# A change to a kernel

A Trainium2 kernel in raw Bass for eight cores. Each change is traced through the code before it is run; then its result is given, and at the end why.

## The inputs

From the reference program:

~~~python
kernel_name = 'mk_adj_preln_d1_adj_r2_ec2c25'
_drawn_inputs = setup_inputs
def setup_inputs(seed: int=0):
    np.random.seed(seed)
    _w = jnp.asarray
    def _rec_inputs():
        import jax
        import jax.numpy as jnp
        _gk = jax.random.key(seed)
        x = 7.22e-05 + 1 * jax.random.normal(jax.random.fold_in(_gk, 1), (32, 256, 1024), jnp.float32)
        _w = (1.0 + jnp.arange(256, dtype=jnp.float32)) ** (-0.5)
        _w = _w / _w.mean()
        _pij = jnp.clip(0.03125 * _w[:, None] * _w[None, :], 0.0, 1.0)
        _a = jax.random.uniform(jax.random.fold_in(_gk, 2), (256, 256)) < _pij
        _a = jnp.logical_or(_a, jnp.swapaxes(_a, -1, -2))
        _a = jnp.logical_or(_a, jnp.eye(256, dtype=bool))
        _af = _a.astype(jnp.float32)
        _af = _af * jax.random.uniform(jax.random.fold_in(_gk, 3), (256, 256), jnp.float32, 0.05, 0.0885215)
        adj = _af
        return (x, adj)
    x, adj = _rec_inputs()
    def _L0_gnn_setup():
        import jax, jax.numpy as jnp
        import numpy as np
        B, S, N = (8, 256, 1024)
        HID = 256
        K = 8
        def _construct_adj(x, k):
            Bn, Sn, Nn = x.shape
            fv = x.mean(axis=1)
            nf = fv / jnp.linalg.norm(fv, axis=1, keepdims=True)
            sim = nf[:, :, None] * nf[:, None, :]
            kk = min(k, Nn - 1)
            _, idx = jax.lax.top_k(sim, kk + 1)
            idx = idx[..., 1:]
            b_ix = jnp.arange(Bn)[:, None, None]
            r_ix = jnp.arange(Nn)[None, :, None]
            adj = jnp.zeros((Bn, Nn, Nn), x.dtype).at[b_ix, r_ix, idx].set(1.0)
            adj = jnp.maximum(adj, jnp.swapaxes(adj, 1, 2))
            d = jnp.arange(Nn)
            adj = adj.at[:, d, d].set(1.0)
            return adj
        def _gc(x, adj, W, b):
            deg = adj.sum(axis=2, keepdims=True)
            deg = jnp.where(deg == 0, jnp.ones_like(deg), deg)
            h = x @ W.T + b
            return jnp.einsum('bij,bjh->bih', adj / deg, h)
        key = jax.random.key(seed)
        k0, k1, k2 = jax.random.split(key, 3)
        x = jax.random.normal(k0, (B, S, N), jnp.float32)
        W1 = jax.random.normal(k1, (HID, S), jnp.float32) * 0.02
        b1 = jnp.zeros((HID,), jnp.float32)
        W2 = jax.random.normal(k2, (S, HID), jnp.float32) * 0.02
        b2 = jnp.zeros((S,), jnp.float32)
        return {'x': x, 'W1': W1, 'b1': b1, 'W2': W2, 'b2': b2}
    _L0_gnn_all = _L0_gnn_setup()
    _L0_gnn_in = {k: v for k, v in _L0_gnn_all.items() if k in ('b1', 'b2')}
    del _L0_gnn_all
    return {'x': x, 'adj': adj, 'L0_gnn_b1': _L0_gnn_in['b1'], 'L0_gnn_b2': _L0_gnn_in['b2']}
def setup_inputs(seed=0):
    import zlib
    import numpy as np
    out = dict(_drawn_inputs(seed))
    spreads = {'L0_gnn_b1': (0.0, 0.403), 'L0_gnn_b2': (0.0, 0.1)}
    factors = {}
    for name, (base, spread) in spreads.items():
        noise = np.random.default_rng([zlib.crc32(name.encode()), seed]).standard_normal(out[name].shape)
        drawn = base * np.exp(spread * noise) if base else spread * noise
        out[name] = jnp.asarray(drawn.astype(out[name].dtype))
    for name, factor in factors.items():
        out[name] = (out[name] * factor).astype(out[name].dtype)
    return out
~~~

## The kernel

This version passes the check below. Parts that the changes do not touch are left out, as marked.

~~~python
import concourse.bass as bass
from concourse import mybir
from contextlib import ExitStack
CORES = 8
def adjacency_gnn_kernel(nc, x, adj, b1, b2, out):
    F32 = mybir.dt.float32
    F16 = mybir.dt.float16
    U32 = mybir.dt.uint32
    I32 = mybir.dt.int32
    ALU = mybir.AluOpType
    ACT = mybir.ActivationFunctionType
    AX = mybir.AxisListType
    B, S, N = x.shape
    P = 128
    KT = S // P
    HALF = 512
    NH = N // HALF
    T = 8
    C = T + 1
    DEG = float(T + 1)
    HS = 1024.0
    EPS = 1e-5
    TINY = 2.0 ** -60
# ... lines 24 to 26 left out
    GROUPS = ((0,), tuple(range(1, B)))
    QUAD = 32
    NQ = P // QUAD
    QW = N // NQ
# ... lines 31 to 34 left out
    with ctx:
        def sb(name, shape, dt=F32):
            return ctx.enter_context(nc.sbuf_tensor(name, shape, dt))
        def sem(name):
            return ctx.enter_context(nc.semaphore(name))
        def sem_per_tile(name):
            return [[sem(f"{name}{n}_{k}") for k in range(KT)] for n in range(B)]
        x_sb = sb("x_sb", [P, B, KT, N])
        h_f32 = sb("h_f32", [P, B, KT, N])
        h_split = sb("h_split", [P, B, 2, KT, N], F16)
        g_f32 = sb("g_f32", [P, B, KT, N])
        g_split = sb("g_split", [P, B, 2, KT, N], F16)
        result = h_f32
        adj_sb = sb("adj_sb", [P, KT, S])
        w_scaled = sb("w_scaled", [P, KT, S])
        w_t32 = sb("w_t32", [P, KT, S])
# ... lines 51 to 61 stand in the diff
        stats = sb("stats", [P, B, KT, NH, 6])
        meanvar = sb("meanvar", [P, B, KT, 2])
        std = sb("std", [P, B, KT])
        nrm = sb("nrm", [P, B, 4, KT])
        rstd = sb("rstd", [P, B, KT])
        nmr = sb("nmr", [P, B, KT])
        g_sum = sb("g_sum", [P, B, KT])
        fv = sb("fv", [P, N + 8])
        fv_rest = sb("fv_rest", [P, N + 8])
        best16 = sb("best16", [P, 2 * T])
        quarter_rest = sb("quarter_rest", [P, QW])
        best64 = sb("best64", [P, 2 * T * NQ + 8])
        best64_rest = sb("best64_rest", [P, 2 * T * NQ + 8])
        best8 = sb("best8", [P, 8])
        best1 = sb("best1", [P, 8])
# ... lines 77 to 83 stand in the diff
        hub_sum = sb("hub_sum", [P, KT, B])
        bq = sb("bq", [P, KT, B, 2])
        gt = sb("gt", [P, KT, B, T])
        gt_sum = sb("gt_sum", [P, KT, B])
        d_sum = sb("d_sum", [P, KT, B])
        q8 = sb("q8", [P, KT, B])
        u2 = sb("u2", [P, B, 2, KT])
        u_split = sb("u_split", [P, B, 2, KT, 1], F16)
        ps_ring = [ctx.enter_context(nc.psum_tensor(f"ps_ring{r}", [P, NH, HALF], F32)) for r in range(RING)]
# ... lines 93 to 103 stand in the diff
                for n in range(B)]
        s_fvset = sem("ranking_buffers_set")
        s_wscale = sem("w_scale_ready")
        s_scales = sem("scales_ready")
        s_wscaled = sem("w_scaled_ready")
        s_whi = sem("w_hi_ready")
        s_chain = sem("dve_chain")
        s_nchain = sem("dve_norm_chain")
# ... lines 112 to 122 left out
        s_csread = sem("colsum_read")
# ... lines 124 to 135 left out
        s_g = sem_per_tile("g_ready")
        s_ghi = sem_per_tile("g_hi_ready")
        s_glo = sem_per_tile("g_lo_ready")
        s_hubset = [sem(f"hub_columns_set{n}") for n in range(B)]
        s_gemm2 = sem("gemm2_done")
        s_xb = sem_per_tile("x_with_bias2_")
        s_o = sem_per_tile("out_ready")
        s_stored = sem("stored")
# ... lines 144 to 149 stand in the diff
        a_h = sem("any_h_ready")
        a_rows = sem("any_rows_ready")
        a_pe = sem("any_psum_filled")
        a_dve = sem("any_psum_read")
        a_stored = sem("any_stored")
        NT = N // P
        UN = KT * NH
        any_x, any_h, any_g = x_sb[:, 0], x_sb[:, 1], x_sb[:, 2]
# ... lines 158 to 163 left out
        any_sum, any_sum1, any_sum2 = fv[0:1, 0:N], fv_rest[0:1, 0:N], g_f32[0:1, 3, 0]
# ... lines 165 to 171 left out
        def read_flag(eng, name):
            eng.wait_ge(s_flag, 1)
            flag = eng.alloc_register("flag_" + name)
            eng.load([flag], flag_int[0:1, 0:1])
            return flag
        def when_flagged(eng, body, flag=None):
            if flag is None:
                flag = read_flag(eng, body.__name__)
            with eng.If_ne(flag, 0):
                for n in range(B):
# ... lines 182 to 194 stand in the diff
        UNIT_OF = {step[:3]: step[3] for step in UNITS}
        GEMM1_ORDER = [step[1:3] for step in PE_ORDER if step[0] in ("gemm1", "gemm1_low", "gemm1_low1")]
        GEMM2_ORDER = [step[1:3] for step in PE_ORDER if step[0] == "gemm2"]
        def unit(kind, n, m):
            return ps_ring[UNIT_OF[kind, n, m]]
        def pieces(n, m):
            halves = [slice(hf * HALF, (hf + 1) * HALF) for hf in range(NH)]
            if (n, m) != GEMM2_ORDER[-1]:
                return halves
            mid = N - HALF // 2
            return halves[:-1] + [slice(N - HALF, mid), slice(mid, N)]
        def pieces_done(n, m):
            return sum(len(pieces(*tile)) for tile in GEMM2_ORDER[:GEMM2_ORDER.index((n, m))])
        SPARE = UNIT_OF["gemm2", B - 2, KT - 1]
        def place(n, m, cols):
            if cols.stop - cols.start < HALF and cols.stop == N:
                return ps_ring[SPARE][:, 0, 0:cols.stop - cols.start]
            start = cols.start % HALF
            return unit("gemm2", n, m)[:, cols.start // HALF, start:start + cols.stop - cols.start]
# ... lines 214 to 218 left out
        def hub_columns(eng, regs, n):
            eng.load(regs, rank_idx[n:n + 1, 0:T])
            return [eng.snap(r, min_val=0, max_val=N - 1) for r in regs]
        def gather(eng, copy, regs, n):
# ... lines 223 to 225 left out
            for t, v in enumerate(hub_columns(eng, regs, n)):
                ins = copy(mv_in[:, :, n, t:t + 1], h_f32[:, n, :, bass.ds(v, 1)])
            ins.then_inc(s_hubs[GROUP_OF[n]], 1)
        block = ctx.enter_context(nc.Block())
        @block.sync
        def _(sp):
            def load(n):
                for k in range(KT):
                    parts = len(x_in[n][k])
                    w = N // parts
# ... lines 236 to 239 left out
            sp.dma_start(adj_sb[:, :, :], adj.rearrange("(m p) s -> p m s", p=P)).then_inc(in_adj, 16)
# ... lines 241 to 243 left out
            for n in range(B):
                for m in range(KT):
                    parts = pieces(n, m)
                    stored = parts if n == B - 1 else [slice(0, N)]
# ... lines 248 to 251 left out
            flag = read_flag(sp, "any_sp")
# ... lines 253 to 255 left out
                    sp.dma_start(any_x[:, k], x[n, k * P:(k + 1) * P, :]).then_inc(a_x, 16)
                sp.wait_ge(a_dve, ITEMS * n + ITEMS)
                for k in range(KT):
                    sp.dma_start(out[n, k * P:(k + 1) * P, :], any_out[:, k]).then_inc(a_stored, 16)
                sp.wait_ge(a_stored, 16 * KT * (n + 1))
            when_flagged(sp, any_sp, flag)
        @block.gpsimd
        def _(pool):
# ... lines 264 to 272 stand in the diff
                pool.tensor_tensor(h_split[:, n, 1, k], h_f32[:, n, k], h_split[:, n, 0, k],
                                   ALU.subtract).then_inc(s_hlo[n][k], 1)
            steps = [0]
            def link(ins):
                steps[0] += 1
                ins.then_inc(s_pchain, 1)
                pool.wait_ge(s_pchain, steps[0])
            def hub_values(n):
                for m in range(KT):
                    pool.wait_ge(s_g[n][m], 1)
                pool.wait_ge(s_excess, GROUP_OF[n] + 1)
                link(pool.tensor_tensor(u2[:, n, 1], g_sum[:, n], d_sum[:, :, n], ALU.add))
                link(pool.tensor_scalar(u2[:, n, 0], u2[:, n, 1], DEG / N, 0.0, ALU.mult, ALU.add))
                link(pool.tensor_copy(u_split[:, n, 0, :, 0], u2[:, n, 0]))
                link(pool.tensor_tensor(u_split[:, n, 1, :, 0], u2[:, n, 0], u_split[:, n, 0, :, 0], ALU.subtract))
            def set_hubs(n):
                columns = hub_columns(pool, regs, n)
                for tiles in ([(m,) for m in range(KT)] if n == 0 else [range(KT)]):
# ... lines 291 to 293 left out
                    ms = slice(tiles[0], tiles[-1] + 1)
                    for v in columns:
                        ins = pool.tensor_copy(g_split[:, n, :, ms, bass.ds(v, 1)], u_split[:, n, :, ms])
                    ins.then_inc(s_hubset[n], len(tiles))
            def add_bias2(n, m):
                pool.wait_ge(in_small, 32)
                pool.wait_ge(s_h[n][m], 1)
                pool.tensor_scalar(x_sb[:, n, m], x_sb[:, n, m], 1.0, b2_t[:, m:m + 1], ALU.mult, ALU.add
                                   ).then_inc(s_xb[n][m], 1)
            regs = [pool.alloc_register(f"pool_hub{t}") for t in range(T)]
# ... lines 304 to 331 stand in the diff
                pool.wait_ge(s_whi, 1)
                pool.tensor_tensor(w_t[:, 1, m], w_t32[:, m], w_t[:, 0, m], ALU.subtract).then_inc(w_ready, 1)
            h_low(1, 0)
            h_low(1, 1)
            h_low(2, 0)
            scales()
            h_low(2, 1)
            h_low(0, 0)
            h_low(0, 1)
            for n in (1, 2):
                gather(pool, pool.tensor_copy, regs, n)
            h_low(3, 0)
            h_low(3, 1)
            for n in range(B):
                hub_values(n)
# ... lines 347 to 366 stand in the diff
                                     ).then_inc(w_ready, 1)
            def colsum_back():
                act.wait_ge(s_best16, 1)
                for q in range(NQ):
                    nc.scalar.activation(fv[0:B, q * QW:(q + 1) * QW], ps_cs[QUAD * q:QUAD * q + B, 0:QW], ACT.Copy
                                         ).then_inc(s_csread, 1)
            def std_dev(n):
                act.wait_ge(s_var, AT[n] + 1)
                nc.scalar.activation(std[:, n], meanvar[:, n, :, 1], ACT.Sqrt, bias=eps_t[:, 0:1],
                                     scale=HS ** -2).then_inc(s_std, 1)
            def h_tiles(n, between=lambda: None):
                act.wait_ge(s_norm, AT[n] + 1)
                for k in range(KT):
                    if (n, k) in H_ON_DVE:
                        continue
                    nc.scalar.activation(h_f32[:, n, k], x_sb[:, n, k], ACT.Relu,
                                         bias=nmr[:, n, k:k + 1], scale=rstd[:, n, k:k + 1],
# ... lines 384 to 386 left out
            def h_tile_sum(n, k):
                act.wait_ge(s_h[n][k], 1)
                nc.scalar.activation(g_f32[:, n, k], h_f32[:, n, k], ACT.Copy, accum_out=mv_in[:, k, n, T:C]
                                     ).then_inc(s_hsum, 1)
            def h_high(n, k):
                act.wait_ge(s_h[n][k], 1)
                nc.scalar.activation(h_split[:, n, 0, k], h_f32[:, n, k], ACT.Copy).then_inc(s_hhi[n][k], 1)
# ... lines 394 to 399 left out
            def set_aside(n, ms=range(KT)):
                for m in ms:
                    act.wait_ge(s_gemm1, GEMM1_ORDER.index((n, m)) + 1)
                    nc.scalar.activation(g_f32[:, n, m], unit("gemm1", n, m)[:, :, :].rearrange("p a n -> p (a n)"),
                                         ACT.Copy).then_inc(s_aside[n][m], 1)
# ... lines 405 to 411 left out
            def g_tiles(n, ms=range(KT)):
                act.wait_ge(s_bias1, GROUP_OF[n] + 1)
                for m in ms:
                    if n in ASIDE:
                        act.wait_ge(s_aside[n][m], 1)
                        product = g_f32[:, n, m]
                    else:
                        act.wait_ge(s_gemm1, GEMM1_ORDER.index((n, m)) + 1)
                        product = unit("gemm1", n, m)[:, :, :].rearrange("p a n -> p (a n)")
                    nc.scalar.activation(g_f32[:, n, m], product, ACT.Relu, bias=bq[:, m, n, 0:1],
                                         scale=sc1[:, m, 0:1], accum_out=g_sum[:, n, m:m + 1]
# ... lines 423 to 428 stand in the diff
            h_high(1, 1)
            h_tiles(2, lambda: std_dev(0))
            h_high(2, 0)
            h_tiles(0, lambda: std_dev(3))
            h_tiles(3)
            h_high(0, 0)
            set_aside(1, (0,))
            colsum_back()
# ... lines 437 to 439 left out
            gather(act, lambda dst, src: nc.scalar.activation(dst, src, ACT.Copy), regs, 0)
# ... lines 441 to 456 left out
            def any_act(n):
                act.wait_ge(a_var, n + 1)
                nc.scalar.activation(std[:, 0], meanvar[:, 0, :, 1], ACT.Sqrt, bias=eps_t[:, 0:1],
                                     scale=HS ** -2).then_inc(a_std, 1)
            when_flagged(act, any_act)
        @block.vector
        def _(dve):
            V = nc.vector
            class Chain:
                def __init__(self, done):
                    self.n = 0
                    self.done = done
                def mark(self, ins):
                    self.n += 1
                    ins.then_inc(self.done, 1)
                def reach(self):
                    dve.wait_ge(self.done, self.n)
                def link(self, ins):
                    self.mark(ins)
                    self.reach()
# ... lines 477 to 482 stand in the diff
            def row_floor():
                cw.reach()
                cw.mark(V.tensor_scalar(st(ROWMAX), st(ROWMAX), TINY, None, ALU.max))
            def row_power():
                cw.reach()
                cw.mark(V.tensor_scalar(st(CPOW).bitcast(I32), st(ROWMAX).bitcast(I32), 0x7F800000, None,
                                       ALU.bitwise_and))
            def row_inverse():
                cw.reach()
                cw.mark(V.reciprocal(st(CINV), st(CPOW)))
            def row_scale():
                cw.reach()
                V.tensor_scalar(st(WSC), st(CINV), 2.0 ** 13, None, ALU.mult).then_inc(s_wscale, 1)
            def bound_bias():
                dve.wait_ge(in_small, 32)
                cw.mark(V.tensor_reduce(setup[:, BND, :].rearrange("p (m o) -> p m o", o=1),
                                       b1_t[:, :].rearrange("p (m o) -> p m o", o=1), AX.X, ALU.max,
                                       apply_absolute_value=True))
            def bound_add():
                cw.reach()
                cw.mark(V.scalar_tensor_tensor(st(BND), st(ROWMAX), 32.0 * S, st(BND), ALU.mult, ALU.add))
            def bound_max():
                cw.reach()
# ... lines 506 to 523 stand in the diff
                c.mark(V.bn_stats(stats[:, n, k, hf], x_sb[:, n, k, hf * HALF:(hf + 1) * HALF]))
            def bn_end(n):
                c.reach()
                for k in range(KT):
                    ins = V.bn_aggr(meanvar[:, n, k], stats[:, n, k].rearrange("p h s -> p (h s)"))
                ins.then_inc(s_var, 1)
            def bn_parts(n):
                return [lambda k=k, hf=hf: bn_part(n, k, hf) for k in range(KT) for hf in range(NH)]
            def bn(n):
                for part in bn_parts(n):
                    part()
                bn_end(n)
            def norm(n, between=()):
                mean, var = meanvar[:, n, :, 0], meanvar[:, n, :, 1]
                y, v, t1, t2 = (nrm[:, n, z] for z in range(4))
                between = list(between) + [lambda: None] * 5
                dve.wait_ge(s_var, AT[n] + 1)
                cn.mark(V.tensor_scalar(v, var, EPS, HS ** -2, ALU.add, ALU.mult))
                between[0]()
                dve.wait_ge(s_std, AT[n] + 1)
                cn.mark(V.reciprocal(y, std[:, n]))
                between[1]()
                cn.reach()
                cn.mark(V.scalar_tensor_tensor(t1, y, -0.5, v, ALU.mult, ALU.mult))
                between[2]()
                cn.reach()
                cn.mark(V.tensor_tensor(t2, t1, y, ALU.mult))
                between[3]()
                cn.reach()
                cn.mark(V.scalar_tensor_tensor(rstd[:, n], t2, 1.5, y, ALU.add, ALU.mult))
                between[4]()
                cn.reach()
                V.scalar_tensor_tensor(nmr[:, n], mean, -1.0, rstd[:, n], ALU.mult, ALU.mult).then_inc(s_norm, 1)
            def h_tile(n, k):
                dve.wait_ge(s_norm, AT[n] + 1)
                c.link(V.tensor_scalar(h_f32[:, n, k], x_sb[:, n, k], rstd[:, n, k:k + 1], nmr[:, n, k:k + 1],
                                       ALU.mult, ALU.add))
# ... lines 561 to 564 left out
            def rank():
                rows = slice(0, B)
                last = QUAD * (NQ - 1) + B
                dve.wait_ge(s_cs, B)
                c.link(V.max(best16[0:last, 0:T], ps_cs[0:last, 0:QW]))
                V.match_replace(quarter_rest[0:last, :], best16[0:last, 0:T], ps_cs[0:last, 0:QW], -1.0
                                ).then_inc(s_best16, 1)
                dve.wait_ge(s_best16, 1)
                c.link(V.max(best16[0:last, T:2 * T], quarter_rest[0:last, :]))
                dve.wait_ge(s_fvset, 3)
                for q in range(NQ):
                    c.mark(V.tensor_copy(best64[rows, 2 * T * q:2 * T * (q + 1)],
                                         best16[QUAD * q:QUAD * q + B, :]))
                c.reach()
                c.link(V.max(best8[rows, :], best64[rows, :]))
                c.link(V.tensor_copy(best1[rows, 0:1], best8[rows, 0:1]))
                c.mark(V.match_replace(best64_rest[rows, :], best1[rows, :], best64[rows, :], -1.0))
                dve.wait_ge(s_csread, NQ)
                c.mark(V.match_replace(fv_rest[rows, :], best1[rows, :], fv[rows, :], -1.0))
                dve.wait_ge(s_chain, c.n - 1)
# ... lines 585 to 593 stand in the diff
                dve.wait_ge(s_h[n][m], 1)
                V.tensor_scalar(x_sb[:, n, m], x_sb[:, n, m], b2_t[:, m:m + 1], None, ALU.add
                                ).then_inc(s_xb[n][m], 1)
            def span(g):
                return slice(GROUPS[g][0], GROUPS[g][-1] + 1)
            def bias1_chain(g):
                i = span(g)
                dve.wait_ge(s_scales, 1)
                dve.wait_ge(s_mv1, g + 1)
                V.tensor_reduce(hub_sum[:, :, i], mv1[:, :, i, 0:T], AX.X, ALU.add).then_inc(s_hubsum, 1)
                V.tensor_copy(mv_sum[:, :, i], mv1[:, :, i]).then_inc(s_mvread, 1)
                dve.wait_ge(s_hubsum, g + 1)
                for m in range(KT):
                    ins = V.tensor_scalar(bq[:, m, i, 0], hub_sum[:, m, i], sc1[:, m, 0:1], b1p[:, m, 0:1],
                                          ALU.mult, ALU.add)
                ins.then_inc(s_bias1, 1)
                for m in range(KT):
                    if m == 0:
                        dve.wait_ge(s_mvread, g + 1)
                    ins = V.tensor_scalar(bq[:, m, i, 1], mv_sum[:, m, i, T], sc1[:, m, 1:2], b1p[:, m, 1:2],
                                          ALU.mult, ALU.add)
                ins.then_inc(s_q, 1)
                dve.wait_ge(s_q, g + 1)
                V.tensor_scalar(q8[:, :, i], bq[:, :, i, 1], 0.0, float(T), ALU.max, ALU.mult).then_inc(s_q8, 1)
            def hub_excess(g):
                i = span(g)
                dve.wait_ge(s_bias1, g + 1)
                for m in range(KT):
                    for n in GROUPS[g]:
                        ins = V.tensor_scalar(gt[:, m, n], mv_sum[:, m, n, 0:T], sc1[:, m, 0:1], bq[:, m, n, 0:1],
                                              ALU.mult, ALU.add)
                c.link(ins)
                c.link(V.tensor_scalar(gt[:, :, i, :], gt[:, :, i, :], 0.0, None, ALU.max))
                c.link(V.tensor_reduce(gt_sum[:, :, i], gt[:, :, i, :], AX.X, ALU.add))
                dve.wait_ge(s_q8, g + 1)
                V.tensor_tensor(d_sum[:, :, i], q8[:, :, i], gt_sum[:, :, i], ALU.subtract).then_inc(s_excess, 1)
            def g_high(n, m):
                dve.wait_ge(s_q8, GROUP_OF[n] + 1)
                dve.wait_ge(s_g[n][m], 1)
                V.tensor_scalar(g_split[:, n, 0, m], g_f32[:, n, m], q8[:, m, n:n + 1], None, ALU.add
                                ).then_inc(s_ghi[n][m], 1)
            def g_low(n, ms=range(KT)):
                for m in ms:
                    dve.wait_ge(s_q8, GROUP_OF[n] + 1)
                    dve.wait_ge(s_ghi[n][m], 1)
                    V.scalar_tensor_tensor(g_split[:, n, 1, m], g_f32[:, n, m], q8[:, m, n:n + 1],
                                           g_split[:, n, 0, m], ALU.add, ALU.subtract).then_inc(s_glo[n][m], 1)
            def output(n):
                for m in range(KT):
                    dve.wait_ge(s_xb[n][m], 1)
                    for z, cols in enumerate(pieces(n, m)):
                        dve.wait_ge(s_gemm2, pieces_done(n, m) + z + 1)
# ... lines 646 to 652 stand in the diff
            part = bn_parts(0)
            norm(2, (lambda: (part[0](), part[1]()), bound_bias, part[2], bound_add))
            part[3]()
# ... lines 656 to 671 stand in the diff
            bias1_chain(0)
            hub_excess(0)
            add_bias2(0, 1)
            bias1_chain(1)
            g_low(0, (0,))
# ... lines 677 to 689 stand in the diff
                dve.wait_ge(a_x, 16 * KT * (n + 1))
                c.link(V.memset(any_ones, 1.0))
                c.link(V.tensor_scalar(setup[:, CINV], setup[:, CPOW], 2.0 ** -13, None, ALU.mult))
                for k in range(KT):
                    for hf in range(NH):
                        c.link(V.bn_stats(stats[:, 0, k, hf], any_x[:, k, hf * HALF:(hf + 1) * HALF]))
                    c.link(V.bn_aggr(meanvar[:, 0, k], stats[:, 0, k].rearrange("p h s -> p (h s)")))
                V.tensor_scalar(nrm[:, 0, 1], meanvar[:, 0, :, 1], EPS, HS ** -2, ALU.add, ALU.mult
# ... lines 698 to 701 left out
                c.link(V.reciprocal(y, std[:, 0]))
                c.link(V.scalar_tensor_tensor(t1, y, -0.5, v, ALU.mult, ALU.mult))
                c.link(V.tensor_tensor(t2, t1, y, ALU.mult))
                c.link(V.scalar_tensor_tensor(t1, t2, 1.5, y, ALU.add, ALU.mult))
                c.link(V.tensor_scalar(rstd[:, 0], t1, 1.0 / HS, None, ALU.mult))
                c.link(V.scalar_tensor_tensor(nmr[:, 0], meanvar[:, 0, :, 0], -1.0, rstd[:, 0], ALU.mult, ALU.mult))
                for k in range(KT):
                    c.link(V.tensor_scalar(any_h[:, k], any_x[:, k], rstd[:, 0, k:k + 1], nmr[:, 0, k:k + 1],
                                           ALU.mult, ALU.add))
# ... lines 711 to 714 left out
                def read(ins):
                    ins.then_inc(a_dve, 1)
                def half(t, hf):
                    return t[:, hf * HALF:(hf + 1) * HALF]
                for hf in range(NH):
                    filled(IT_SUM + hf)
                    read(V.tensor_scalar(half(any_sum, hf), any_bank(IT_SUM + hf)[0:1, :], 0.0, None, ALU.add))
# ... lines 722 to 724 left out
                c.link(V.match_replace(fv_rest[0:1, :], best1[0:1, :], fv[0:1, :], -1.0))
                c.link(V.max(hubs8[0:1, :], any_sum1))
                c.link(V.match_replace(any_sum2, hubs8[0:1, :], any_sum1, -1.0))
                c.link(V.tensor_tensor(row_hub, any_sum1, any_sum2, ALU.not_equal))
                c.link(V.tensor_scalar(row_zero, any_sum, 0.0, None, ALU.is_equal))
                c.link(V.tensor_scalar(row_some, row_zero, -1.0, 1.0, ALU.mult, ALU.add))
# ... lines 731 to 735 left out
                for j in range(NT):
                    for hf in range(NH):
# ... lines 738 to 742 left out
                        else:
                            c.link(V.tensor_scalar(dst, any_bank(e), 1.0, None, ALU.min))
                            diag = any_adj[:, j, j * P:(j + 1) * P]
                            read(V.tensor_tensor(diag, diag, ident[:, :], ALU.max))
                for hf in range(NH):
                    filled(IT_DEG + hf)
                    read(V.reciprocal(half(any_rdeg, hf), any_bank(IT_DEG + hf)))
                dve.wait_ge(a_dve, ITEMS * n + IT_DEG + NH)
                for u in range(UN):
# ... lines 752 to 754 left out
                    c.link(V.tensor_tensor(dst, any_bank(IT_G + u), half(any_rdeg, hf), ALU.mult))
                    c.link(V.tensor_scalar(dst, dst, setup[:, CINV, m:m + 1], b1_t[:, m:m + 1], ALU.mult, ALU.add))
# ... lines 757 to 760 left out
                for u in range(UN):
                    m, hf = divmod(u, NH)
                    filled(IT_OUT + u)
                    dst = half(any_out[:, m], hf)
                    c.link(V.tensor_tensor(dst, any_bank(IT_OUT + u), half(any_rdeg, hf), ALU.mult))
                    c.link(V.tensor_scalar(dst, dst, setup[:, CINV, m:m + 1], b2_t[:, m:m + 1], ALU.mult, ALU.add))
                    read(V.tensor_tensor(dst, dst, half(any_x[:, m], hf), ALU.add))
                dve.wait_ge(s_chain, c.n)
            when_flagged(dve, any_dve)
        @block.tensor
# ... lines 771 to 776 stand in the diff
                    for m in range(KT):
                        at = (k * KT + m) * P
                        ins = nc.tensor.transpose(ps_ring[0][:, 0, at:at + P], w_scaled[:, m, k * P:(k + 1) * P],
                                                  ident[:, :])
                ins.then_inc(w_transposed, 1)
            def colsum(n):
                for k in range(KT):
                    pe.wait_ge(s_h[n][k], 1)
                    for q in range(NQ):
                        ins = MM(ps_cs[QUAD * q:QUAD * (q + 1), 0:QW], onehot[:, QUAD - n:2 * QUAD - n],
                                 h_f32[:, n, k, q * QW:(q + 1) * QW],
                                 start=(n == ARRIVAL[0] and k == 0), stop=(n == ARRIVAL[-1] and k == KT - 1))
                ins.then_inc(s_cs, 1)
            HIGH = ((0, 0, 0), (1, 0, 0), (0, 0, 1), (1, 0, 1))
            LOW = ((0, 1, 0), (0, 1, 1))
            def unit_free(kind, n, m):
                at = UNITS.index((kind, n, m, UNIT_OF[kind, n, m]))
                last = [step for step in UNITS[:at] if step[3] == UNIT_OF[kind, n, m]]
                if last:
                    before, bn, bm, _ = last[-1]
# ... lines 797 to 800 left out
            def gemm1(n, m, terms=None, starts=True, ends=True):
# ... lines 802 to 808 left out
                for z, (w, src, ready) in enumerate(products):
                    pe.wait_ge(ready, 1)
                    for hf in range(NH):
                        ins = MM(unit("gemm1", n, m)[:, hf], w[:, m * P:(m + 1) * P],
                                 src[:, hf * HALF:(hf + 1) * HALF], start=starts and z == 0,
                                 stop=ends and z == len(products) - 1)
                if ends:
                    ins.then_inc(s_gemm1, 1)
            def gemm1_high(n, m):
                gemm1(n, m, HIGH, ends=False)
            def gemm1_high0(n, m):
# ... lines 820 to 824 left out
            def gemm1_low0(n, m):
# ... lines 826 to 828 left out
            def gemm2(n, m):
                pe.wait_ge(w_ready, 1 + KT)
                unit_free("gemm2", n, m)
                terms = [(w_t[:, w, k], g_split[:, n, l, k], k)
                         for w, l, k in sorted(HIGH + LOW, key=lambda term: term[2])]
                for cols in pieces(n, m):
                    if cols.stop - cols.start < HALF:
                        pe.wait_ge(s_o[n - 1][KT - 1], NH)
                    for z, (w, src, k) in enumerate(terms):
                        pe.wait_ge(s_hubset[n], k + 1 if n == 0 else KT)
# ... lines 839 to 844 stand in the diff
                    MM(ps_ring[2][:, 0], ident[:, :], x_sb[:, ARRIVAL[0], 0, 0:HALF], start=True, stop=True)
            def matvec(g):
                i = slice(GROUPS[g][0], GROUPS[g][-1] + 1)
                pe.wait_ge(s_hubs[g], len(GROUPS[g]))
                if g > 0:
                    pe.wait_ge(s_mvread, g)
                for n in GROUPS[g]:
                    for k in range(KT):
# ... lines 853 to 855 left out
                for m in range(KT):
                    for k in range(KT):
                        ins = MM(mv1[:, m, i].rearrange("p i j -> p (i j)"),
                                 w_t32[:, k, m * P:(m + 1) * P],
                                 mv_in[:, k, i].rearrange("p i j -> p (i j)"),
                                 start=k == 0, stop=k == KT - 1)
                ins.then_inc(s_mv1, 1)
            for step in PE_ORDER:
# ... lines 864 to 870 stand in the diff
                        pe.wait_ge(a_h, n + 1)
                    else:
                        pe.wait_ge(a_dve, ITEMS * n + e + 1 - BANKS)
                    for z, (lhs, rhs) in enumerate(pairs):
                        ins = MM(any_bank(e)[0:rows, 0:cols], lhs, rhs, start=z == 0, stop=z == len(pairs) - 1)
                    ins.then_inc(a_pe, 1)
                def stage(e):
                    pe.wait_ge(a_dve, ITEMS * n + e)
# ... lines 879 to 886 left out
                for hf in range(NH):
                    item(IT_SUM + hf, [(any_ones[:, 0:1], any_h[:, k, hf * HALF:(hf + 1) * HALF])
                                       for k in range(KT)], rows=1)
# ... lines 890 to 923 left out
~~~

## The check

Each version is built for the chip and then run in the instruction-level simulator with its race detector on. The run must end, and the outputs must be finite and agree with the reference within bounds. A version can fail by a data race, a semaphore race, a deadlock, NaN or inf, wrong values, a read of memory that it has not written, or a refusal by the build. The simulator fills memory that was never written with NaN and refuses most reads of bytes that still belong to an earlier tile. The race detector takes semaphore waits and drains, with what follows from them, as order. Queue order serves between TensorE's matmuls and transposes, except in the row-tile case below; on another engine it does not order a compute instruction's write after an earlier compute instruction's read, whatever the distance. It also counts as data races, when nothing orders them, two engines on one PSUM bank and 32-partition quadrant, reads included; two matmuls from different row tiles of one tiling mode into one bank and quadrant; and two Pool instructions in which different Q7 cores both read or both write the same 16 partitions, the cores being counted from each operand's start partition. A wait on an engine's compute instruction covers its earlier compute instructions. Most reads of SBUF or PSUM bytes last written under another tensor's name are refused, padding included.

## Change 1, to the kernel above

~~~diff
--- before.py
+++ after.py
@@ -51,11 +51,17 @@
         w_t = sb("w_t", [P, 2, KT, S], F16)
         ident = sb("ident", [P, P])
         onehot = sb("onehot", [P, 2 * 32])
+        ramp = sb("ramp", [P, QUAD])
+        ramp_t = sb("ramp_t", [P, QUAD])
+        ones = sb("ones", [1, P])
+        rows_used = sb("rows_used", [P, 1])
+        scratch = sb("scratch", [P, 1])
+        bound_row = sb("bound_row", [1, 4])
         eps_t = sb("eps_t", [P, 1])
         b1_t = sb("b1_t", [P, KT])
         b2_t = sb("b2_t", [P, KT])
-        setup = sb("setup", [P, 9, KT])
-        ROWMAX, CPOW, CINV, WSC, BND, BOUND, POWERS, LARGEST, PSC = range(9)
+        setup = sb("setup", [P, 7, KT])
+        ROWMAX, CPOW, CINV, WSC, BND, BOUND, LARGEST = range(7)
         sc1 = sb("sc1", [P, KT, 2])
         b1p = sb("b1p", [P, KT, 2])
         sc2 = sb("sc2", [P, KT])
@@ -77,7 +83,7 @@
         hubs8 = sb("hubs8", [P, 8])
         rank_idx = sb("rank_idx", [P, 8], U32)
         fv_min = sb("fv_min", [P, 1])
-        zero_flag = sb("zero_flag", [P, 2])
+        zero_flag = sb("zero_flag", [P, 1])
         flag_int = sb("flag_int", [P, 1], I32)
         mv_in = sb("mv_in", [P, KT, B, C])
         mv_sum = sb("mv_sum", [P, KT, B, C])
@@ -93,11 +99,20 @@
         ps_cs = ctx.enter_context(nc.psum_tensor("ps_cs", [P, HALF], F32))
         ps_mv = ctx.enter_context(nc.psum_tensor("ps_mv", [P, HALF], F32))
         mv1 = ps_mv[:, 0:KT * B * C].rearrange("p (m i j) -> p m i j", m=KT, i=B)
+        ps_bound_row = ps_mv[0:1, P:2 * P]
+        ps_bound = ps_mv[:, 2 * P:2 * P + 2]
+        ps_flag = ps_mv[0:1, 3 * P:3 * P + 1]
         consts = sem("consts")
         in_adj = sem("in_adj")
         in_small = sem("in_small")
         s_bound = sem("layer1_bound_ready")
+        s_bound_row = sem("layer1_bound_in_a_row")
+        s_bound_max = sem("layer1_bound_of_all_rows")
+        s_bound_all = sem("layer1_bound_on_all_partitions")
+        s_large = sem("layer1_bound_copied")
         s_cleared = sem("constants_cleared")
+        s_ident = sem("identity_ready")
+        s_ichain = sem("dve_identity_chain")
         w_transposed = sem("w_transposed")
         w_ready = sem("w_ready")
         x_in = [[[sem(f"x_in{n}_{k}_{hf}") for hf in range(NH if n == ARRIVAL[0] else 1)] for k in range(KT)]
@@ -144,6 +159,7 @@
         s_flag = sem("flag_ready")
         s_flagrows = sem("flag_rows_ready")
         s_flagall = sem("flag_of_all_rows_ready")
+        s_lib = sem("pool_library_loaded")
         a_x = sem("any_x_in")
         a_var = sem("any_var_ready")
         a_std = sem("any_std_ready")
@@ -182,13 +198,14 @@
                     body(n)
         PE_ORDER = (("warm", 4), ("weights",), ("gemm1", 1, 0, 0), ("gemm1_high", 1, 1, 1), ("colsum", 1),
                     ("colsum", 2), ("gemm1_low", 1, 1, 1),
-                    ("gemm1_high0", 2, 0, 2), ("colsum", 0), ("gemm1_low0", 2, 0, 2), ("colsum", 3),
+                    ("gemm1_high0", 2, 0, 2), ("bound_row",), ("colsum", 0), ("gemm1_low0", 2, 0, 2), ("bound_all",), ("colsum", 3),
                     ("gemm1_high1", 2, 0, 2), ("gemm1_high", 2, 1, 0), ("gemm1_low1", 2, 0, 2),
                     ("gemm1_low", 2, 1, 0),
                     ("gemm1_high", 0, 0, 1), ("gemm1_low", 0, 0, 1), ("matvec", 0),
                     ("gemm1_high", 0, 1, 2), ("matvec", 1), ("gemm1_low", 0, 1, 2), ("gemm1_high", 3, 0, 0),
                     ("gemm1_high", 3, 1, 1), ("gemm1_low", 3, 0, 0), ("gemm1_low", 3, 1, 1),
                     ("gemm2", 0, 0, 2), ("gemm2", 0, 1, 0), ("gemm2", 1, 0, 1), ("gemm2", 1, 1, 2),
+                    ("flag",),
                     ("gemm2", 2, 0, 0), ("gemm2", 2, 1, 1), ("gemm2", 3, 0, 2), ("gemm2", 3, 1, 0))
         UNITS = [(step[0].split("_")[0],) + step[1:] for step in PE_ORDER
                  if step[0] in ("gemm1", "gemm1_high0", "gemm1_high", "gemm2")]
@@ -264,9 +281,10 @@
             pool.memset(ident[:, :], 0.0).then_inc(s_cleared, 1)
             pool.memset(onehot[:, :], 0.0).then_inc(s_cleared, 1)
             pool.memset(eps_t[:, :], EPS * HS ** -2).then_inc(consts, 1)
-            pool.wait_ge(s_cleared, 2)
-            pool.affine_select(out=ident[:, :], in_=ident[:, :], compare_op=ALU.not_equal, fill=1.0,
-                               base=0, pattern=[[-1, P]], channel_multiplier=1).then_inc(consts, 1)
+            pool.memset(ones[:, :], 1.0).then_inc(consts, 1)
+            pool.memset(rows_used[:, :], 0.0).then_inc(s_cleared, 1)
+            pool.memset(scratch[:, :], 0.0).then_inc(s_cleared, 1)
+            pool.wait_ge(s_cleared, 4)
             pool.memset(onehot[:, 32:33], 1.0).then_inc(consts, 1)
             def h_low(n, k):
                 pool.wait_ge(s_hhi[n][k], 1)
@@ -304,28 +322,17 @@
             pool.memset(best1[:, :], FILLER).then_inc(s_fvset, 1)
             pool.memset(fv[:, N:N + 8], FILLER).then_inc(s_fvset, 1)
             pool.memset(best64[:, 2 * T * NQ:], FILLER).then_inc(s_fvset, 1)
-            def weights_scaled():
-                pool.wait_ge(s_wscale, 1)
-                for m in range(KT):
-                    pool.tensor_scalar(w_scaled[:, m], adj_sb[:, m], setup[:, WSC, m:m + 1], 1.0, ALU.mult, ALU.mult
-                                       ).then_inc(s_wscaled, 1)
+            pool.tensor_scalar(scratch[:, :], scratch[:, :], 1.0, 1.0, ALU.mult, ALU.mult).then_inc(s_lib, 1)
             def scales():
-                pool.wait_ge(s_bound, 1)
-                link(pool.partition_all_reduce(setup[:, LARGEST, :], setup[:, POWERS, :], P,
-                                               bass.bass_isa.ReduceOp.max))
-                link(pool.tensor_scalar(setup[:, PSC, 0:1], setup[:, LARGEST, 1:2], -2.0 ** 11, 1.0,
-                                        ALU.mult, ALU.mult))
-                link(pool.tensor_scalar(setup[:, PSC, 1:2], setup[:, LARGEST, 0:1], 2.0 ** -11, 1.0,
-                                        ALU.mult, ALU.mult))
-                psc, pinv = setup[:, PSC, 0:1], setup[:, PSC, 1:2]
-                pool.tensor_scalar(sc1[:, :, 0], setup[:, CPOW, :], psc, 2.0 ** -13 / HS / DEG, ALU.mult, ALU.mult)
-                pool.tensor_scalar(sc1[:, :, 1], setup[:, CPOW, :], psc, 2.0 ** -13 / HS / N, ALU.mult, ALU.mult)
-                pool.tensor_scalar(sc2[:, :], setup[:, CPOW, :], pinv, 2.0 ** -13 / DEG, ALU.mult, ALU.mult)
+                pool.wait_ge(s_large, 1)
+                large, inverse = setup[:, LARGEST, 0:1], setup[:, LARGEST, 1:2]
+                pool.tensor_scalar(sc1[:, :, 0], setup[:, CPOW, :], inverse, 2.0 ** -2 / HS / DEG, ALU.mult, ALU.mult)
+                pool.tensor_scalar(sc1[:, :, 1], setup[:, CPOW, :], inverse, 2.0 ** -2 / HS / N, ALU.mult, ALU.mult)
+                pool.tensor_scalar(sc2[:, :], setup[:, CPOW, :], large, 2.0 ** -24 / DEG, ALU.mult, ALU.mult)
                 pool.wait_ge(in_small, 32)
                 for z in range(2):
-                    ins = pool.tensor_scalar(b1p[:, :, z], b1_t[:, :], psc, 1.0, ALU.mult, ALU.mult)
+                    ins = pool.tensor_scalar(b1p[:, :, z], b1_t[:, :], inverse, 2.0 ** 11, ALU.mult, ALU.mult)
                 ins.then_inc(s_scales, 1)
-            weights_scaled()
             pool.wait_ge(w_ready, 1)
             pool.tensor_copy(w_t[:, 0], w_t32[:, :, :]).then_inc(s_whi, 1)
             for m in range(KT):
@@ -347,20 +354,21 @@
                 set_hubs(n)
                 for tile in BIAS2_ON_POOL.get(n, ()):
                     add_bias2(*tile)
-            pool.wait_ge(s_flagrows, 1)
-            pool.partition_all_reduce(zero_flag[:, 1:2], zero_flag[:, 0:1], P, bass.bass_isa.ReduceOp.max
-                                      ).then_inc(s_flagall, 1)
-            pool.wait_ge(s_flagall, 1)
-            pool.tensor_copy(flag_int[:, :], zero_flag[:, 1:2]).then_inc(s_flag, 1)
+            pool.wait_ge(s_lib, 1)
         @block.scalar
         def _(act):
             act.dma_start(b1_t[:, :], b1.rearrange("(m p) -> p m", p=P),
                           allow_slow_non_contiguous=True).then_inc(in_small, 16)
             act.dma_start(b2_t[:, :], b2.rearrange("(m p) -> p m", p=P),
                           allow_slow_non_contiguous=True).then_inc(in_small, 16)
-            act.wait_ge(consts, 3)
+            act.wait_ge(consts, 1)
             nc.scalar.activation(std[:, 0, 0:1], eps_t[:, 0:1], ACT.Sqrt).then_inc(s_warm, 1)
             act.wait_ge(s_warm, 1)
+            def weights_scaled():
+                act.wait_ge(s_wscale, 1)
+                for m in range(KT):
+                    nc.scalar.activation(w_scaled[:, m], adj_sb[:, m], ACT.Copy, scale=setup[:, WSC, m:m + 1]
+                                         ).then_inc(s_wscaled, 1)
             def weights_back():
                 act.wait_ge(w_transposed, 1)
                 nc.scalar.activation(w_t32[:, :, :].rearrange("p k s -> p (k s)"), ps_ring[0][:, 0], ACT.Copy
@@ -423,6 +431,7 @@
                                          ).then_inc(s_g[n][m], 1)
             regs = [act.alloc_register(f"act_hub{t}") for t in range(T)]
             std_dev(1)
+            weights_scaled()
             h_tiles(1, weights_back)
             std_dev(2)
             h_high(1, 0)
@@ -477,6 +486,20 @@
             def st(j):
                 return setup[:, j, :]
             c, cn, cw = Chain(s_chain), Chain(s_nchain), Chain(s_wchain)
+            ci = Chain(s_ichain)
+            def identity():
+                ci.link(V.memset(ramp[:, 0:1], 0.0))
+                for w in (1, 2, 4, 8, 16):
+                    ci.link(V.tensor_scalar(ramp[:, w:2 * w], ramp[:, 0:w], float(w), None, ALU.add))
+                ci.link(V.transpose(ramp_t[:, :], ramp[:, :]))
+                dve.wait_ge(s_cleared, 4)
+                for q in range(NQ):
+                    rows = slice(QUAD * q, QUAD * (q + 1))
+                    ins = V.tensor_tensor(ident[rows, rows], ramp[rows, :], ramp_t[rows, :], ALU.is_equal)
+                    ins.then_inc(s_ident, 1)
+                for q in range(NQ):
+                    ins = V.memset(rows_used[QUAD * q:QUAD * q + B, :], 1.0)
+                ins.then_inc(s_ident, 1)
             def row_max():
                 dve.wait_ge(in_adj, 16)
                 cw.mark(V.tensor_reduce(st(ROWMAX), adj_sb[:, :, :], AX.X, ALU.max, apply_absolute_value=True))
@@ -506,18 +529,21 @@
                 cw.mark(V.tensor_reduce(setup[:, BOUND, 0:1], st(BND), AX.X, ALU.max))
             def bound_floor():
                 cw.reach()
-                cw.mark(V.tensor_scalar(setup[:, BOUND, 0:1], setup[:, BOUND, 0:1], TINY, None, ALU.max))
+                V.tensor_scalar(setup[:, BOUND, 0:1], setup[:, BOUND, 0:1], TINY, None, ALU.max
+                                ).then_inc(s_bound, 1)
+            def bound_largest():
+                dve.wait_ge(s_bound_row, 1)
+                cw.mark(V.tensor_reduce(bound_row[:, 0:1], ps_bound_row, AX.X, ALU.max))
             def bound_power():
                 cw.reach()
-                cw.mark(V.tensor_scalar(setup[:, POWERS, 0:1].bitcast(I32), setup[:, BOUND, 0:1].bitcast(I32),
+                cw.mark(V.tensor_scalar(bound_row[:, 2:3].bitcast(I32), bound_row[:, 0:1].bitcast(I32),
                                        0x7F800000, None, ALU.bitwise_and))
             def bound_inverse():
                 cw.reach()
-                cw.mark(V.reciprocal(setup[:, BOUND, 1:2], setup[:, POWERS, 0:1]))
-            def bound_negate():
-                cw.reach()
-                V.tensor_scalar(setup[:, POWERS, 1:2], setup[:, BOUND, 1:2], -1.0, None, ALU.mult
-                                ).then_inc(s_bound, 1)
+                V.reciprocal(bound_row[:, 3:4], bound_row[:, 2:3]).then_inc(s_bound_max, 1)
+            def bound_copy():
+                dve.wait_ge(s_bound_all, 1)
+                V.tensor_copy(setup[:, LARGEST, :], ps_bound).then_inc(s_large, 1)
             def bn_part(n, k, hf):
                 if hf < len(x_in[n][k]):
                     dve.wait_ge(x_in[n][k][hf], 16)
@@ -585,9 +611,14 @@
                 c.link(V.max(hubs8[rows, :], best64_rest[rows, :]))
                 V.max_index(rank_idx[rows, :], hubs8[rows, :], fv_rest[rows, :]).then_inc(s_rank, 1)
             def smallest_sum():
-                c.link(V.tensor_reduce(fv_min[0:B, :], fv[0:B, 0:N], AX.X, ALU.min))
-                V.tensor_scalar(zero_flag[0:B, 0:1], fv_min[0:B, :], 0.0, None, ALU.is_le
+                last = QUAD * (NQ - 1) + B
+                dve.wait_ge(s_csread, NQ)
+                c.link(V.tensor_reduce(fv_min[0:last, :], ps_cs[0:last, 0:QW], AX.X, ALU.min))
+                V.tensor_scalar(zero_flag[0:last, :], fv_min[0:last, :], 0.0, None, ALU.is_le
                                 ).then_inc(s_flagrows, 1)
+            def flag_out():
+                dve.wait_ge(s_flagall, 1)
+                V.tensor_copy(flag_int[0:1, :], ps_flag).then_inc(s_flag, 1)
             regs = [dve.alloc_register(f"hub{t}") for t in range(T)]
             def add_bias2(n, m):
                 dve.wait_ge(in_small, 32)
@@ -646,7 +677,7 @@
                         V.scalar_tensor_tensor(result[:, n, m, cols], place(n, m, cols),
                                                sc2[:, m:m + 1], x_sb[:, n, m, cols], ALU.mult, ALU.add
                                                ).then_inc(s_o[n][m], 1)
-            V.memset(zero_flag[:, :], 0.0)
+            identity()
             bn(1)
             norm(1, (row_max, row_floor, row_power, row_inverse, row_scale))
             bn(2)
@@ -656,16 +687,18 @@
             bound_max()
             bn_end(0)
             part = bn_parts(3)
-            norm(0, (part[0], bound_floor, part[1], bound_power))
+            norm(0, (part[0], bound_floor, part[1]))
+            part[2]()
+            bound_largest()
+            part[3]()
+            bound_power()
             bound_inverse()
-            part[2]()
-            bound_negate()
-            part[3]()
             bn_end(3)
             norm(3)
             for n, k in H_ON_DVE:
                 h_tile(n, k)
             h_high(2, 1)
+            bound_copy()
             rank()
             gather(dve, V.tensor_copy, regs, 3)
             h_high(3, 1)
@@ -677,13 +710,14 @@
             g_high(0, 1)
             g_low(0, (1,))
             hub_excess(1)
+            smallest_sum()
             g_low(1)
             output(0)
             g_low(2)
             output(1)
             g_low(3)
+            flag_out()
             output(2)
-            smallest_sum()
             output(3)
             dve.wait_ge(s_chain, c.n)
             def any_dve(n):
@@ -771,6 +805,7 @@
         def _(pe):
             MM = nc.tensor.matmul
             pe.wait_ge(consts, 3)
+            pe.wait_ge(s_ident, NQ + 1)
             def weights():
                 pe.wait_ge(s_wscaled, KT)
                 for k in range(KT):
@@ -839,6 +874,16 @@
                         ins = MM(place(n, m, cols), w[:, m * P:(m + 1) * P], src[:, cols],
                                  start=z == 0, stop=z == len(terms) - 1)
                     ins.then_inc(s_gemm2, 1)
+            def bound_row_of_all():
+                pe.wait_ge(s_bound, 1)
+                nc.tensor.transpose(ps_bound_row, setup[:, BOUND, 0:1], ident[:, :]).then_inc(s_bound_row, 1)
+            def bound_to_all():
+                pe.wait_ge(s_bound_max, 1)
+                MM(ps_bound, ones[:, :], bound_row[:, 2:4], start=True, stop=True).then_inc(s_bound_all, 1)
+            def flag():
+                pe.wait_ge(s_flagrows, 1)
+                last = QUAD * (NQ - 1) + B
+                MM(ps_flag, zero_flag[0:last, :], rows_used[0:last, :], start=True, stop=True).then_inc(s_flagall, 1)
             def warm(count):
                 pe.wait_ge(x_in[ARRIVAL[0]][0][0], 16)
                 for _ in range(count):
@@ -864,7 +909,8 @@
                 {"colsum": colsum, "gemm1": gemm1, "gemm1_high": gemm1_high,
                  "gemm1_high0": gemm1_high0, "gemm1_high1": gemm1_high1,
                  "gemm1_low": gemm1_low, "gemm1_low0": gemm1_low0, "gemm1_low1": gemm1_low1,
-                 "gemm2": gemm2, "matvec": matvec, "warm": warm, "weights": weights}[step[0]](*step[1:3])
+                 "gemm2": gemm2, "matvec": matvec, "warm": warm, "weights": weights,
+                 "bound_row": bound_row_of_all, "bound_all": bound_to_all, "flag": flag}[step[0]](*step[1:3])
             def any_pe(n):
                 def item(e, pairs, rows=P, cols=HALF):
                     if e < BANKS:
~~~

### Trace

1. Hunks in order.
 - Buffers: adds `ramp`, `ramp_t`, `ones`, `rows_used`, `scratch`, `bound_row`. `setup` shrinks from 9 rows to 7 and `zero_flag` from 2 columns to 1.
 - PSUM: three new views of the `ps_mv` bank, and new semaphores.
 - `PE_ORDER`: gains `bound_row`, `bound_all`, `flag`.
 - Pool: loses the identity, `weights_scaled`, both all-reduces and the flag copy; gains memsets, a `scratch` op and `s_lib`.
 - ACT: gains `weights_scaled`, and its first wait becomes `consts` 1.
 - DVE: gains `identity`, `bound_largest`, `bound_copy`, `flag_out`; `smallest_sum` moves and reads `ps_cs`.
 - PE: waits on `s_ident`, and gets three new functions.

2. Start counts. Pool raises `consts` at `eps_t`, `ones`, `onehot[:, 32:33]`, which is 3; PE waits 3. ACT waits 1, and the first increment in Pool's queue is `eps_t`, the buffer that ACT reads. All three come from one engine. `s_cleared` is raised by `ident`, `onehot`, `rows_used`, `scratch`: 4, which both Pool and DVE wait for. `s_ident` gets one per q, 4, plus one after the last `rows_used` memset: 5 = `NQ + 1`. The three unmarked memsets precede the marked one, so the wait covers them.

3. Is `ident` an identity? `ramp[:, 0:1]` = 0; w=1 fills column 1, w=4 fills 4..7, w=16 fills 16..31, each linked. So ramp[p, j] = j. The Trainium skill's Vector page says the DVE transpose works in separate 32×32 blocks; that gives ramp_t[p, j] = p mod 32 in each quadrant. Equality in `ident[rows, rows]` is 1 on the diagonal. Off-diagonal blocks hold Pool's zeros, with `dve.wait_ge(s_cleared, 4)` ordering the overwrite. Both inputs of each compare start in one quadrant, so the different-quadrant hang does not arise.

4. `weights_scaled` on ACT. It reads `adj_sb` and `WSC`. `s_wscale` comes from DVE, which had waited `in_adj` 16, so the DMA is covered. A Copy with a [P,1] scale is an ordinary scale operand. PE waits `s_wscaled` KT = 2, and two increments arrive. Can ACT stall? `std_dev(1)` runs first and raises `s_std`, which `norm(1)` needs; `row_scale` follows in between[4]. `weights_back` comes later, inside `h_tiles(1)`. No loop of waits.

5. The bound's values. `bound_floor` raises `s_bound`; PE transposes [128,1] into `ps_mv[0:1, 128:256]`, one row of 128 fp32. `bound_largest` reduces it to `bound_row[:, 0:1]`, column 2 gets the power, column 3 its reciprocal, each after `cw.reach()`. `MM(ps_bound, ones, bound_row[:, 2:4])` has K=1, M=128, N=2 and writes the power and inverse on all partitions. Column 1 of `bound_row` is never written and never read.
 Old `sc1`: inverse·2^11·2^-13 = inverse·2^-2, the new constant. Old `sc2`: large·2^-11·2^-13 = large·2^-24, equal. `b1p`: inverse·2^11, equal. The old negation made a max select the smallest inverse, which is the inverse of the largest power.

6. Does `bound_largest` deadlock DVE? It waits for PE's `bound_row` step, behind `gemm1` 1, `colsum` 1 and 2 and `gemm1_high0` of item 2. These need h of 1 and 2, the h_high calls (1,0), (1,1), (2,0) on ACT, and h_low of 1 on Pool. ACT reaches `h_tiles(2, lambda: std_dev(0))` with `bn_end(0)` already issued and `norm(2)` done. `h_high(2, 0)` follows, before anything that needs `bn_end(3)`. Pool's h_low(1,*) stand before `scales()`. The exception would be a tile of item 2 in `H_ON_DVE`, whose h_tile follows `norm(3)`. That tuple is left out; the loop's place after `norm(3)` fits a tile of item 3, but no printed line settles it.

7. Does `bound_copy` deadlock? It waits for `bound_all`, behind `colsum(0)` and `gemm1_low0(2,0)`. h of 0 is ACT's after `norm(0)`; its `std_dev(3)` needs `bn_end(3)`, which DVE issues after `bound_inverse` and before `bound_copy`. h_low(2,0) precedes `scales()` on Pool. `colsum(3)` stands after `bound_all`. Pool's `scales()` waits `s_large`, and h_low(2,1), behind it, is needed first by `gemm1_low1`, later on PE. No cycle.

8. Bank `ps_mv`. `mv1` occupies 2·4·9 = 72 columns; the views start at 128, 256 and 384. The PSUM page's rule is one engine per bank and quadrant. The transpose is read by DVE before `s_bound_max`, for which PE waits before `bound_all`. `bound_copy` reads before `rank()`, and `matvec(0)` needs a gather that follows `s_rank`, so that read is ordered. `flag` writes after `s_flagrows`; DVE's `mv1` reads in `bias1_chain(1)` are earlier on DVE. `flag_out` reads after `s_flagall`. Each start clears only bits, and no group in this bank is open then. The K=1 matmul is the only small row tile here.

9. Flag. `last` = 100. `ps_cs` rows 32q..32q+31 are all written by colsum's 32-column one-hot, so rows 0..99 are defined. Unused rows are 0 and give flag 1, but `rows_used` is 0 there; rows 32q+n, n<4, carry 1. The sum is nonzero exactly when a real column sum is ≤ 0. ACT also reads `ps_cs` in `colsum_back`; `dve.wait_ge(s_csread, NQ)` closes that pair. `zero_flag` and `fv_min` are written on 0..99 and read only there. `flag_int[0:1]` is the one cell that `read_flag` loads.

10. Waiting around `flag`. `smallest_sum` precedes `g_low(1)`, so `s_flagrows` does not depend on later PE work. `flag_out` follows `output(1)`, whose gemm2 steps precede `flag`. No cycle. `s_flag` now rises before `output(2)`, so could an engine enter the fallback early? PE, ACT and SP read the flag at their own tails; DVE's branch follows `output(3)`. SP's waits at lines 253 to 255 are left out. With positive random h sums the branch is not taken here.

11. Pool neighbours. `scratch` is cleared before `wait_ge(s_cleared, 4)` and then scaled in place. All wide Pool operands start at partition 0, and so do the narrow ones of its compute instructions, so no two cores share partitions. The final wait on `s_lib` is met by one increment. `s_pchain` counts are taken dynamically in `link`, so the removed links upset nothing. `sc1`, `sc2` and `b1p` precede the marked last write of `s_scales`.

12. Weighing: no printed line yields a fault. The riskiest new access is DVE's read of `ps_cs` in `smallest_sum` beside ACT's, closed by `dve.wait_ge(s_csread, NQ)`; next is the shared `ps_mv` bank, closed by `s_flagrows` and `s_rank`. The residual doubt is a deadlock through the unseen `H_ON_DVE`. The forecast is a pass.

Verdict before the run: it passes the check (chance of passing: 84 in 100).

### Result

The version passed the check. It also gave the right result on a Trainium2 chip.

## Why change 1 passed

A near version failed with a data race:

~~~text
RaceCondition: Serialization hazard (Pool instruction with Q7 core 2 writing SBUF partitions 32-47 then Pool instruction with Q7 core 0 writing SBUF partitions 32-47): the earlier instruction is Pool instruction #11 and engine Pool is only synchronized with Pool instructions through #10 when the current instruction issues; two Q7 cores both reading, or both writing, the same 16 SBUF partitions at the same time can corrupt data and hang the Pool engine (seen on trn2 hardware). Make the Pool engine wait for the earlier instruction's completion before it issues the current one.
Earlier instruction:
[cut]
~~~

From that version to this one:

~~~diff
--- before.py
+++ after.py
@@ -199,5 +199,5 @@
         PE_ORDER = (("warm", 4), ("weights",), ("gemm1", 1, 0, 0), ("gemm1_high", 1, 1, 1), ("colsum", 1),
                     ("colsum", 2), ("gemm1_low", 1, 1, 1),
-                    ("gemm1_high0", 2, 0, 2), ("colsum", 0), ("gemm1_low0", 2, 0, 2), ("bound_row",), ("colsum", 3), ("bound_all",),
+                    ("gemm1_high0", 2, 0, 2), ("bound_row",), ("colsum", 0), ("gemm1_low0", 2, 0, 2), ("bound_all",), ("colsum", 3),
                     ("gemm1_high1", 2, 0, 2), ("gemm1_high", 2, 1, 0), ("gemm1_low1", 2, 0, 2),
                     ("gemm1_low", 2, 1, 0),
@@ -287,7 +287,4 @@
             pool.wait_ge(s_cleared, 4)
             pool.memset(onehot[:, 32:33], 1.0).then_inc(consts, 1)
-            for q in range(NQ):
-                ins = pool.memset(rows_used[QUAD * q:QUAD * q + B, :], 1.0)
-            ins.then_inc(consts, 1)
             def h_low(n, k):
                 pool.wait_ge(s_hhi[n][k], 1)
@@ -496,9 +493,12 @@
                     ci.link(V.tensor_scalar(ramp[:, w:2 * w], ramp[:, 0:w], float(w), None, ALU.add))
                 ci.link(V.transpose(ramp_t[:, :], ramp[:, :]))
-                dve.wait_ge(s_cleared, 1)
+                dve.wait_ge(s_cleared, 4)
                 for q in range(NQ):
                     rows = slice(QUAD * q, QUAD * (q + 1))
                     ins = V.tensor_tensor(ident[rows, rows], ramp[rows, :], ramp_t[rows, :], ALU.is_equal)
                     ins.then_inc(s_ident, 1)
+                for q in range(NQ):
+                    ins = V.memset(rows_used[QUAD * q:QUAD * q + B, :], 1.0)
+                ins.then_inc(s_ident, 1)
             def row_max():
                 dve.wait_ge(in_adj, 16)
@@ -805,6 +805,6 @@
         def _(pe):
             MM = nc.tensor.matmul
-            pe.wait_ge(consts, 4)
-            pe.wait_ge(s_ident, NQ)
+            pe.wait_ge(consts, 3)
+            pe.wait_ge(s_ident, NQ + 1)
             def weights():
                 pe.wait_ge(s_wscaled, KT)
~~~

The easiest place to break was the small ones-pattern in `rows_used`, whose writes start at partitions 0, 32, 64 and 96. In the near version Pool made them with `pool.memset(rows_used[QUAD * q:QUAD * q + B, :], 1.0)`, right behind the full-height `pool.memset(onehot[:, 32:33], 1.0)`. The deciding rule is the checker's, stated in the check: cores are counted from the operand's start partition. Core 2 of a full-height memset writes partitions 32-47, while core 0 of the q=1 memset, starting at 32, writes partitions 32-35 within the same 16. The message as printed does not name the earlier instruction's operand, but the printed lines leave only the `onehot` column. The q=0 memset covers only partitions 0 to 3, and the earlier clears lie behind `pool.wait_ge(s_cleared, 4)`, which fits "only synchronized ... through #10".

In this version the four memsets run on DVE, so no Pool instruction starts off partition 0 there. The move needs two orders. `dve.wait_ge(s_cleared, 4)` puts Pool's zeroing of `rows_used` before DVE's ones; a wait for 1 would cover only `ident`. The last memset's `s_ident` increment and `pe.wait_ge(s_ident, NQ + 1)`, which is 5, put the ones before the PE's flag matmul. With both, the run shows no race. The `PE_ORDER` line differs between the two versions as well, but a hazard between two Pool instructions does not turn on it.

The trace in hindsight. The forecast was right. Steps 2 and 11 decided it: step 2 for the counts 3, 4 and 5, step 11 for "All wide Pool operands start at partition 0". The trace never asked why the quadrant-offset `rows_used` writes sit on DVE, so it reached the real risk only in passing and ranked the `ps_cs` read above it.



Step 6 guessed at `H_ON_DVE`, and step 8's `s_rank` order before ACT's gather and step 10's tails rested on left-out lines. The simulator run settles the deadlock doubt and the `ps_mv` and `ps_cs` orders for these inputs; the chip run gave the right result too. The fallback branch was likely not taken, so its behaviour is not run.

To carry over. When small writes at partitions 32, 64 or 96 are added or moved, check on Pool whether any Pool instruction before or after them writes the same 16 partitions with another core and no wait or drain between; if they move to another engine, check that its wait counts up to the clear of that very buffer and that the reader's wait covers the last write.
